# A change to a kernel

A Trainium2 kernel in Tile for eight cores. Each change is traced through the code before it is run; then its result is given, and at the end why.

## The inputs

From the reference program:

~~~python
kernel_name = 'mk_adaln_ffn_d1_seqx_r2_6b2e8a'
~~~

The reference program's inputs, by name, type and shape, before any split over the cores:

~~~text
x: bfloat16 [32, 128, 2048]
cond_128: bfloat16 [32, 128]
L0_cond_W0: bfloat16 [128, 128]
L0_cond_b0: bfloat16 [128]
L0_cond_W1: bfloat16 [128, 128]
L0_cond_b1: bfloat16 [128]
L0_cond_W2: bfloat16 [128, 8]
L0_cond_b2: bfloat16 [8]
L0_cond_weight: bfloat16 [8, 128, 128, 1]
L0_cond_bias_k: bfloat16 [8, 128]
L0_ffn_weight: bfloat16 [2048, 2048]
L0_ffn_bias: bfloat16 [2048]
L0_ffn_gate_w: bfloat16 [8, 2048]
L0_ffn_in_channel_scale: bfloat16 [8, 2048]
L0_ffn_out_channel_scale: bfloat16 [8, 2048]
~~~

## The kernel

This version passes the check below.

~~~python
import concourse.bass as bass
import concourse.tile as tile
from concourse import mybir
from concourse.masks import make_identity
from concourse.libnrt import PhysicalAddress
from concourse.kernels.custom_comms.operand import get_peer_info
from concourse.replica_groups import logical_to_physical_core_id
from contextlib import ExitStack
BF = mybir.dt.bfloat16
F32 = mybir.dt.float32
I8 = mybir.dt.int8
ACTF = mybir.ActivationFunctionType
ALU = mybir.AluOpType
AX = mybir.AxisListType
CORES = ("core_a", "core_b", "hbm")
def input_shard_spec():
    return {
        "x": (CORES, None, None),
        "cond_128": (CORES, None),
    }
def kernel(tc, ins, outs):
    nc = tc.nc
    out = outs[0].rearrange("b o h -> (b o) h")
    P = 128
    NB = 4
    H = 2048
    HC = H // P
    NJ = 4
    JW = 512
    SL = JW // 8
    E = 8
    NR = NJ * NB + 4
    NW = 8
    ND = 9
    G = 16
    HH = HC // 2
    x = ins["x"]
    W = ins["L0_ffn_weight"].rearrange("(j r q) h -> j r q h", j=NJ, r=8)
    ET = mybir.EngineType
    PE, POOL, ACT, DVE = ET.PE, ET.Pool, ET.Activation, ET.DVE
    with ExitStack() as ctx:
        const = ctx.enter_context(tc.tile_pool(name="const", bufs=1))
        work = ctx.enter_context(tc.tile_pool(name="work", bufs=2))
        ps_z = ctx.enter_context(tc.tile_pool(name="ps_z", bufs=2, space=bass.MemoryType.PSUM))
        ps_s = ctx.enter_context(tc.tile_pool(name="ps_s", bufs=2, space=bass.MemoryType.PSUM))
        ps_m = ctx.enter_context(tc.tile_pool(name="ps_m", bufs=4, space=bass.MemoryType.PSUM))
        recv = const.tile([P, NR - ND - NW, 7, JW], BF, name="recv")
        rx = nc.dram_tensor("rx_rounds", [7, ND, P, JW], BF)
        wt = const.tile([P, NJ, 2, 8, HH * SL], BF, name="wt")
        wi = const.tile([P, NJ, 2, 8, HH * SL], I8, name="wi")
        wts = const.tile([P, NJ, HC, SL], I8, name="wts")
        T1 = wi[:, 0].rearrange("p h r f -> p (h r f)").bitcast(BF).rearrange("p (r f) -> p r f", r=8)
        T2 = wi[:, 1].rearrange("p h r f -> p (h r f)").bitcast(BF).rearrange("p (r f) -> p r f", r=8)
        T4 = wi[:, 2].rearrange("p h r f -> p (h r f)").bitcast(BF).rearrange("p (r f) -> p r f", r=8)
        cc = ctx.enter_context(tc.collective(replica_groups=[list(range(8))], sems=2 * NJ + NR + 1,
                                             shared_outs=[recv[:], rx[:], wt[:], wi[:]]))
        sched = ExitStack()
        sched.enter_context(tc.manual_schedule(engines={PE, POOL, ACT, DVE}))
        def ctile(shape, dt, name):
            return const.tile(shape, dt, name=name)
        def column(v):
            return v.rearrange("(d o) -> d o", o=1)
        embT = ctile([P, NB], BF, "embT")
        W0 = ctile([P, P], BF, "W0")
        W1 = ctile([P, P], BF, "W1")
        W2 = ctile([P, E], BF, "W2")
        b01 = ctile([P, 2], BF, "b01")
        b0f = ctile([P, 1], F32, "b0f")
        b1f = ctile([P, 1], F32, "b1f")
        zero = ctile([P, 1], F32, "zero")
        warm = ctile([P, 2], F32, "warm")
        b2Pf = ctile([P, 1], F32, "b2Pf")
        b2 = ctile([P, E], BF, "b2")
        wkP = ctile([P, E, P], BF, "wkP")
        bkP = ctile([P, P], BF, "bkP")
        wn = ctile([P, H], BF, "wn")
        xs = [ctile([P, H], BF, f"x{b}") for b in range(NB)]
        fb = ctile([P, H], BF, "fb")
        sc = ctile([P, H], BF, "sc")
        oc = ctile([P, JW], BF, "oc")
        ident = ctile([P, P], BF, "ident")
        ones = ctile([P, P], BF, "ones")
        scr = xs[3]
        nc.vector.memset(scr[:, 0:JW], 0.0)
        nc.vector.memset(zero[:], 0.0)
        nc.vector.memset(ones[:], 1.0 / G)
        nc.vector.memset(bkP[:], 0.0)
        nc.vector.memset(sc[:], 0.0)
        us = [ctile([P, HC, P], BF, f"yT{b}") for b in range(NB)]
        wnb = [wn[:], us[NB - 1][:].rearrange("p c t -> p (c t)")]
        def load_w(j, eng, pid):
            k = j % 2
            eng.dma_start(out=wnb[j // 2][k * SL:(k + 1) * SL, :],
                          in_=W[j, bass.ds(pid, 1), :, :].rearrange("r q h -> (r q) h"))
        def load_fb(c0, c1):
            nc.gpsimd.dma_start(out=fb[:, c0:c1], in_=ins["L0_ffn_bias"][c0:c1].rearrange("(o k) -> o k", o=1)
                                .broadcast_to([P, c1 - c0]))
        half = H // 2
        nc.sync.dma_start(out=embT[:], in_=ins["cond_128"].rearrange("b d -> d b"),
                          allow_slow_non_contiguous=True)
        nc.scalar.dma_start(out=W0[:], in_=ins["L0_cond_W0"][:, :])
        nc.sync.dma_start(out=b01[:, 0:1], in_=column(ins["L0_cond_b0"]), allow_slow_non_contiguous=True)
        nc.scalar.dma_start(out=W1[:], in_=ins["L0_cond_W1"][:, :])
        nc.scalar.activation(warm[:, 0:1], zero[:], ACTF.Gelu)
        nc.sync.dma_start(out=b01[:, 1:2], in_=column(ins["L0_cond_b1"]), allow_slow_non_contiguous=True)
        nc.scalar.dma_start(out=xs[0][:, 0:half], in_=x[0, :, 0:half])
        pid_s = nc.sync.partition_id()
        load_w(0, nc.sync, pid_s)
        nc.scalar.dma_start(out=wkP[:], in_=ins["L0_cond_weight"].rearrange("k (g e) i u -> (k g) e (i u)", e=E))
        nc.sync.dma_start(out=xs[0][:, half:H], in_=x[0, :, half:H])
        nc.sync.dma_start(out=xs[1][:], in_=x[1])
        nc.gpsimd.dma_start(out=W2[:], in_=ins["L0_cond_W2"][:, :])
        nc.gpsimd.dma_start(out=b2[:], in_=ins["L0_cond_b2"].rearrange("(o k) -> o k", o=1).broadcast_to([P, E]))
        make_identity(nc, ident[:])
        nc.gpsimd.dma_start(out=bkP[:].rearrange("(k g) o -> k g o", g=G)[:, 0, :], in_=ins["L0_cond_bias_k"][:, :])
        nc.gpsimd.dma_start(out=sc[96:96 + E, :], in_=ins["L0_ffn_gate_w"][:, :])
        nc.gpsimd.dma_start(out=sc[0:E, :], in_=ins["L0_ffn_in_channel_scale"][:, :])
        nc.gpsimd.dma_start(out=sc[32:32 + E, :], in_=ins["L0_ffn_in_channel_scale"][:, :])
        for j in range(NJ):
            nc.gpsimd.dma_start(out=oc[32 * j:32 * j + E, :], in_=ins["L0_ffn_out_channel_scale"][:, j * JW:(j + 1) * JW])
        rpad, rT = [], []
        for i in range(2):
            rpad.append(ctile([P, 4, 32], BF, f"rpad{i}"))
            nc.gpsimd.memset(rpad[i][:], 0.0)
        for b in range(NB):
            rT.append(ctile([P, P], BF, f"rT{b}"))
        ob = [ctile([P, 2 * JW], BF, f"ob{t}") for t in range(NB)]
        Ss = [[ctile([P, HH, P], BF, f"S{i}{k}") for k in range(3)] for i in range(2)]
        pid_p = nc.gpsimd.partition_id()
        nc.vector.tensor_copy(b0f[:], b01[:, 0:1])
        nc.vector.tensor_copy(b1f[:], b01[:, 1:2])
        mask = ctile([P, G], BF, "mask")
        maskf = ctile([P, G], F32, "maskf")
        nc.vector.reduce_sum(maskf[:], ident[:].rearrange("p (k g) -> p g k", g=G), axis=AX.X)
        nc.vector.tensor_copy(mask[:], maskf[:])
        b2k = ctile([P, E], F32, "b2k")
        nc.vector.reduce_sum(b2k[:], ident[:].rearrange("p (k g) -> p k g", g=G), axis=AX.X)
        nc.vector.tensor_tensor(b2k[:], b2k[:], b2[:], ALU.mult)
        nc.vector.reduce_sum(b2Pf[:], b2k[:], axis=AX.X)
        W2r = ctile([P, E, G], BF, "W2r")
        nc.vector.tensor_copy(W2r[:], W2[:].unsqueeze(2).broadcast_to([P, E, G]))
        wps = ps_z.tile([P, JW], F32, name="wps", tag="z")
        def warm_pe(n, cols=JW):
            for _ in range(n):
                nc.tensor.matmul(wps[:, 0:cols], scr[:, 0:P], scr[:, 0:cols], start=True, stop=True)
        def mtile(name):
            return ps_m.tile([P, 512], F32, name=name, tag="m")
        def stile(name, shape, dt):
            return ps_s.tile(shape, dt, name=name, tag="s")
        warm_pe(5)
        h1p = mtile("h1p")
        nc.tensor.matmul(h1p[:, 0:NB], W0[:], embT[:], start=True, stop=True)
        h1 = ctile([P, NB], BF, "h1")
        nc.scalar.activation(h1[:], h1p[:, 0:NB], ACTF.Gelu, bias=b0f[:, 0:1])
        warm_pe(1)
        h2p = mtile("h2p")
        nc.tensor.matmul(h2p[:, 0:NB], W1[:], h1[:], start=True, stop=True)
        h2 = ctile([P, NB], BF, "h2")
        nc.scalar.activation(h2[:], h2p[:, 0:NB], ACTF.Gelu, bias=b1f[:, 0:1])
        nc.scalar.activation(warm[:, 1:2], zero[:], ACTF.Exp)
        warm_pe(2)
        attp = mtile("attp")
        lgTp = mtile("lgTp")
        for b in range(NB):
            nc.tensor.matmul(attp[:, b * E:(b + 1) * E], h2[:, b:b + 1].broadcast_to([P, P]), W2[:],
                             start=True, stop=True)
        nc.tensor.matmul(lgTp[:, 0:NB], W2r[:].rearrange("p k g -> p (k g)"), h2[:], start=True, stop=True)
        lg = ctile([P, NB, E], F32, "lg")
        nc.vector.tensor_tensor(lg[:], attp[:, 0:NB * E].rearrange("p (b k) -> p b k", k=E),
                                b2[:].unsqueeze(1).broadcast_to([P, NB, E]), ALU.add)
        mx = ctile([P, NB], F32, "mx")
        nc.vector.reduce_max(mx[:], lg[:], axis=AX.X)
        lgT = ctile([P, NB], F32, "lgT")
        nc.vector.scalar_tensor_tensor(lgT[:], lgTp[:, 0:NB], b2Pf[:, 0:1], mx[:], op0=ALU.add, op1=ALU.subtract)
        exT = ctile([P, NB], BF, "exT")
        nc.scalar.activation(exT[:], lgT[:], ACTF.Exp)
        sel = ctile([P, NB, G], BF, "sel")
        nc.vector.tensor_tensor(sel[:], mask[:].unsqueeze(1).broadcast_to([P, NB, G]),
                                exT[:].unsqueeze(2).broadcast_to([P, NB, G]), ALU.mult)
        def transpose_w(j):
            k = j % 2
            wp = stile("wp", [P, HC, SL], BF)
            for c in range(HC):
                nc.tensor.transpose(wp[:, c, :], wnb[j // 2][k * SL:(k + 1) * SL, c * P:(c + 1) * P],
                                    ident[k * SL:(k + 1) * SL, k * SL:(k + 1) * SL])
            for hh in range(2):
                cs = slice(hh * HH, (hh + 1) * HH)
                nc.scalar.activation(wts[:, j, cs, :], wp[:, cs, :], ACTF.Sign)
        def transpose_w23(h8):
            wp = stile("wp", [P, 8, P], BF)
            for c8 in range(8):
                c = 8 * h8 + c8
                nc.tensor.transpose(wp[:, c8, :], wnb[1][:, c * P:(c + 1) * P], ident[:])
            for j in (2, 3):
                nc.scalar.activation(wts[:, j, 8 * h8:8 * h8 + 8, :], wp[:, :, (j - 2) * SL:(j - 1) * SL], ACTF.Sign)
        def gather_w(j, hh):
            sem = cc.sems[2 * j + hh]
            cc.remote_dma_broadcast_einops(wi[:, j, hh], wts[:, j, hh * HH:(hh + 1) * HH, :].rearrange("p c q -> p (c q)"),
                                           remote_sem=sem, repeat="R p f -> S p R f")
            cc.wait_inc(sem, 16, acquire=[wi[:, j, hh]])
        def conv(eng, j, *quarters):
            for k in quarters:
                f = slice((k % 2) * (HH * SL // 2), (k % 2 + 1) * (HH * SL // 2))
                (nc.scalar.copy if eng is nc.scalar else eng.tensor_copy)(wt[:, j, k // 2, :, f], wi[:, j, k // 2, :, f])
        warm_pe(3)
        smp = mtile("smp")
        nc.tensor.matmul(smp[:, 0:NB], ones[:], exT[:], start=True, stop=True)
        rs = ctile([P, NB], F32, "rs")
        nc.vector.reciprocal(rs[:], smp[:, 0:NB])
        awp = ps_z.tile([P, E, NB * G], F32, name="awp", tag="z")
        for e in range(E):
            nc.tensor.matmul(awp[:, e, :], wkP[:, e, :], sel[:].rearrange("p b g -> p (b g)"), start=True, stop=True)
        aws = [ctile([P, P], BF, f"aw{b}") for b in range(NB)]
        def agg_evac(b):
            nc.vector.tensor_scalar(aws[b][:].rearrange("p (g e) -> p e g", e=E),
                                    awp[:].rearrange("p e (b g) -> p e b g", g=G)[:, :, b, :],
                                    rs[:, b:b + 1], None, op0=ALU.mult)
        att = ctile([P, NB], BF, "att")
        nc.vector.tensor_tensor(att[:], exT[:], rs[:], ALU.mult)
        agg_evac(0)
        abp = mtile("abp")
        for b in range(NB):
            nc.tensor.matmul(abp[:, b * P:(b + 1) * P], att[:, b:b + 1].broadcast_to([P, P]), bkP[:],
                             start=True, stop=True)
        ab = ctile([P, NB, P], F32, "ab")
        nc.vector.tensor_copy(ab[:].rearrange("p b t -> p (b t)"), abp[:])
        agg_evac(1)
        transpose_w(0)
        gather_w(0, 0)
        gather_w(0, 1)
        load_w(1, nc.gpsimd, pid_p)
        nc.gpsimd.dma_start(out=xs[2][:], in_=x[2])
        load_fb(0, JW)
        load_w(2, nc.gpsimd, pid_p)
        load_w(3, nc.gpsimd, pid_p)
        conv(nc.gpsimd, 0, 0, 2)
        def gate_t():
            gTp = stile("gTp", [P, HC * E], BF)
            for c in range(HC):
                nc.tensor.transpose(gTp[:, c * E:(c + 1) * E], sc[96:96 + E, c * P:(c + 1) * P],
                                    ident[96:96 + E, 96:96 + E])
            nc.vector.tensor_copy(gT[:].rearrange("p c e -> p (c e)"), gTp[:])
        gT = ctile([P, HC, E], BF, "gT")
        def y_part(b, biased_from=2, qs=(0, 2, 1, 3)):
            yT = us[b]
            for q in qs:
                yp = mtile("yp")
                biased = q >= biased_from
                if biased:
                    nc.tensor.matmul(yp[:], att[:, b:b + 1].broadcast_to([P, P]),
                                     bkP[:].unsqueeze(1).broadcast_to([P, 4, P]),
                                     start=True, stop=False, skip_group_check=True)
                for c4 in range(4):
                    c = q * 4 + c4
                    nc.tensor.matmul(yp[:, c4 * P:(c4 + 1) * P], xs[b][:, c * P:(c + 1) * P], aws[b][:],
                                     start=not biased, stop=True, skip_group_check=True)
                dst = yT[:, q * 4:(q + 1) * 4, :]
                src = yp[:].rearrange("p (c t) -> p c t", t=P)
                if biased:
                    nc.scalar.copy(dst, src)
                else:
                    nc.vector.tensor_tensor(dst, src, ab[:, b, :].unsqueeze(1).broadcast_to([P, 4, P]), ALU.add)
        def route_part(b, split=False):
            yT = us[b]
            lp = stile("lp", [P, E], F32)
            order = [q * 4 + c4 for q in (0, 2, 1, 3) for c4 in range(4)]
            for n, c in enumerate(order):
                nc.tensor.matmul(lp[:], yT[:, c, :], gT[:, c, :], start=(n == 0), stop=(n == HC - 1))
            nm = work.tile([P, 1], F32, name="nm")
            nc.vector.tensor_reduce(nm[:], lp[:], axis=AX.X, op=ALU.max, negate=True)
            re = work.tile([P, E], F32, name="re")
            rsum = work.tile([P, 1], F32, name="rsum")
            nc.scalar.activation(re[:], lp[:], ACTF.Exp, bias=nm[:, 0:1], accum_out=rsum[:, 0:1])
            rrec = work.tile([P, 1], F32, name="rrec")
            def recip():
                nc.vector.reciprocal(rrec[:], rsum[:])
            def scale():
                nc.vector.tensor_scalar(rpad[b % 2][:, :, 0:E], re[:].unsqueeze(1).broadcast_to([P, 4, E]),
                                        rrec[:, 0:1], None, op0=ALU.mult)
            if split:
                return recip, scale
            recip()
            scale()
        def r_part(b):
            rTp = stile("rTp", [P, P], BF)
            nc.tensor.transpose(rTp[:], rpad[b % 2][:].rearrange("p a b -> p (a b)"), ident[:])
            nc.vector.tensor_copy(rT[b][:], rTp[:])
        def s_mm(b):
            sp = [mtile("sp") for _ in range(4)]
            for hf in range(2):
                for c4 in range(4):
                    for g in range(2):
                        c = hf * 8 + g * 4 + c4
                        nc.tensor.matmul(sp[hf * 2 + g][:, c4 * P:(c4 + 1) * P],
                                         sc[32 * g:32 * g + E, c * P:(c + 1) * P], rT[b][32 * g:32 * g + E, :],
                                         start=True, stop=True)
            return sp
        def u_mul(b, sp, q):
            cs = slice(4 * q, 4 * q + 4)
            nc.vector.tensor_tensor(us[b][:, cs, :], us[b][:, cs, :], sp[q][:].rearrange("p (c t) -> p c t", t=P),
                                    ALU.mult)
        def s_part(b):
            sp = s_mm(b)
            for q in range(4):
                u_mul(b, sp, q)
        def o_part(t, p):
            ops = [stile("op", [P, JW], F32) for _ in range(2)]
            for k in range(2):
                j = 2 * p + k
                nc.tensor.matmul(ops[k][:], rT[t][32 * j:32 * j + E, :], oc[32 * j:32 * j + E, :], start=True, stop=True)
            for k in range(2):
                nc.scalar.copy(ob[t][:, k * JW:(k + 1) * JW], ops[k][:])
        def oscale(t, cols):
            c0 = cols.start % (2 * JW)
            return ob[t][:, c0:c0 + cols.stop - cols.start]
        zst = []
        pending = []
        def evac():
            if not pending:
                return
            t, cols, zp, added = pending.pop(0)
            w = cols.stop - cols.start
            zo = xs[t][:, cols]
            if not added:
                nc.vector.tensor_tensor(zo, zo, fb[:, cols], ALU.add)
            zm = work.tile([P, JW], BF, name="zm")
            nc.vector.tensor_tensor(zm[:, 0:w], zp[:, 0:w], oscale(t, cols), ALU.mult)
            nc.vector.tensor_tensor(zo, zm[:, 0:w], zo, ALU.add)
            zst.append((t, cols, zo))
        def main(j, t, hooks=(), added=False, at=1, r0=0, r1=8):
            hooks = dict(hooks)
            w = (r1 - r0) * SL
            cols = slice(j * JW + r0 * SL, j * JW + r1 * SL)
            zp = ps_z.tile([P, 512], F32, name="zp", tag="z")
            wv = wt[:, j].rearrange("p h r (c q) -> p h c r q", q=SL)
            for k in range(4):
                for c in range(4 * k, 4 * k + 4):
                    nc.tensor.matmul(zp[:, 0:w].rearrange("p (r q) -> p r q", q=SL), us[t][:, c, :],
                                     wv[:, c // HH, c % HH, r0:r1], start=(c == 0), stop=(c == HC - 1))
                if k == at:
                    evac()
                for f, a in hooks.get(k, ()):
                    f(*a)
            if added:
                nc.vector.tensor_tensor(xs[t][:, cols], xs[t][:, cols], fb[:, cols], ALU.add)
            pending.append((t, cols, zp, added))
        def B(j, hh):
            return wt[:, j, hh]
        def sum_s(pair):
            A1, A2 = us[2 * pair], us[2 * pair + 1]
            lo, hi = slice(0, HH), slice(HH, HC)
            S1, S2, S4 = (s[:] for s in Ss[pair])
            nc.vector.tensor_tensor(S1, A2[:, lo, :], A2[:, hi, :], ALU.add)
            nc.vector.tensor_tensor(S2, S1, A1[:, lo, :], ALU.subtract)
            nc.vector.tensor_tensor(S4, A1[:, hi, :], S2, ALU.subtract)
            nc.vector.tensor_tensor(A2[:, lo, :], A1[:, lo, :], A2[:, lo, :], ALU.subtract)
        def sum_t(p, which):
            jA, jB = 2 * p, 2 * p + 1
            o, a, b = {1: (T1, B(jB, 0), B(jA, 0)), 2: (T2, B(jB, 1), T1), 3: (B(jB, 0), B(jB, 1), B(jB, 0)),
                       4: (T4, B(jA, 1), T2)}[which]
            for h in range(2):
                r = slice(4 * h, 4 * h + 4)
                nc.vector.tensor_tensor(o[:, r], a[:, r], b[:, r], ALU.subtract)
        def add_bias(t, p):
            cols = slice(2 * p * JW, (2 * p + 2) * JW)
            nc.vector.tensor_tensor(xs[t][:, cols], xs[t][:, cols], fb[:, cols], ALU.add)
        def finish(t, cols, zin):
            w = cols.stop - cols.start
            zo = xs[t][:, cols]
            zm = work.tile([P, JW], BF, name="zm")
            nc.vector.tensor_tensor(zm[:, 0:w], zin, oscale(t, cols), ALU.mult)
            nc.vector.tensor_tensor(zo, zm[:, 0:w], zo, ALU.add)
            zst.append((t, cols, zo))
        def wino(pair, p, hooks=(), r0=0, r1=8):
            hooks = dict(hooks)
            ta, tb, jA, jB = 2 * pair, 2 * pair + 1, 2 * p, 2 * p + 1
            w = (r1 - r0) * SL
            colA = slice(jA * JW + r0 * SL, jA * JW + r1 * SL)
            colB = slice(jB * JW + r0 * SL, jB * JW + r1 * SL)
            S1, S2, S4 = (s[:] for s in Ss[pair])
            X, Y, Z = (mtile("zw") for _ in range(3))
            lo, hi = slice(0, HH), slice(HH, HC)
            P1 = work.tile([P, JW], F32, name="P1", bufs=1)
            U2 = work.tile([P, JW], F32, name="U2", bufs=1)
            U3 = work.tile([P, JW], F32, name="U3", bufs=1)
            ZF = work.tile([P, JW], F32, name="ZF", bufs=1)
            def add(o, i0, i1):
                nc.vector.tensor_tensor(o[:, 0:w], i0[:, 0:w], i1[:, 0:w], ALU.add)
            products = [(X, us[ta][:, lo], B(jA, 0)), (Y, S2, T2), (Z, S1, T1), (Y, us[tb][:, lo], B(jB, 0)),
                        (X, us[ta][:, hi], B(jA, 1)), (Z, S4, B(jB, 1)), (Y, us[tb][:, hi], T4)]
            for n, (acc, a, bm) in enumerate(products):
                bv = bm.rearrange("p r (c q) -> p c r q", q=SL)
                for c in range(HH):
                    nc.tensor.matmul(acc[:, 0:w].rearrange("p (r q) -> p r q", q=SL), a[:, c, :], bv[:, c, r0:r1],
                                     start=(n < 3 and c == 0), stop=(c == HH - 1), skip_group_check=True)
                if n == 0:
                    nc.scalar.copy(P1[:, 0:w], X[:, 0:w])
                elif n == 1:
                    add(U2, Y, P1)
                elif n == 3:
                    add(U3, Y, P1)
                    add(ZF, Z, U3)
                    finish(tb, colB, ZF[:, 0:w])
                elif n == 4:
                    finish(ta, colA, X[:, 0:w])
                elif n == 5:
                    add(ZF, Z, U2)
                    finish(ta, colB, ZF[:, 0:w])
                elif n == 6:
                    add(ZF, Y, P1)
                    finish(tb, colA, ZF[:, 0:w])
                for f, args in hooks.get(n, ()):
                    f(*args)
        gate_t()
        y_part(0)
        agg_evac(2)
        agg_evac(3)
        route_part(0)
        y_part(1, 0, (0, 1))
        r_part(0)
        s_part(0)
        conv(nc.scalar, 0, 1, 3)
        main(0, 0, {0: [(y_part, (1, 4, (2,)))], 1: [(y_part, (1, 4, (3,))), (transpose_w, (1,))],
                    2: [(route_part, (1,))], 3: [(y_part, (2, 2, (0, 2))), (r_part, (1,))]})
        gather_w(1, 0)
        gather_w(1, 1)
        nc.gpsimd.dma_start(out=xs[3][:], in_=x[3])
        load_fb(JW, H)
        y_part(2, 2, (1, 3))
        s_part(1)
        transpose_w23(0)
        gather_w(2, 0)
        gather_w(3, 0)
        conv(nc.gpsimd, 1, 0, 1)
        conv(nc.vector, 1, 2, 3)
        main(0, 1, {0: [(route_part, (2,))], 1: [(o_part, (0, 0)), (transpose_w23, (1,))], 2: [(r_part, (2,))]}, at=2)
        gather_w(2, 1)
        gather_w(3, 1)
        conv(nc.gpsimd, 2, 0, 1)
        s_part(2)
        o_part(1, 0)
        sum_t(0, 1)
        y_part(3, 4, (0, 1))
        main(1, 0, {0: [(y_part, (3, 2, (2, 3)))], 1: [(route_part, (3,)), (sum_t, (0, 2))], 2: [(r_part, (3,))]}, at=1)
        s_part(3)
        o_part(2, 0)
        conv(nc.scalar, 2, 2, 3)
        main(1, 1, {0: [(sum_s, (1,)), (o_part, (3, 0))], 1: [(conv, (nc.scalar, 3, 0, 1, 2, 3)), (sum_t, (0, 4))],
                    2: [(add_bias, (2, 0)), (add_bias, (3, 0))]}, at=0)
        def part2():
            sum_s(0)
            o_part(0, 1)
            o_part(1, 1)
        wino(1, 0, {0: [(evac, ()), (sum_t, (0, 3))], 2: [(sum_t, (1, 1))], 4: [(sum_t, (1, 2)), (part2, ())],
                    5: [(sum_t, (1, 3))], 6: [(sum_t, (1, 4))]})
        wino(0, 1, {0: [(add_bias, (0, 1)), (add_bias, (1, 1))], 4: [(o_part, (2, 1)), (o_part, (3, 1))],
                    5: [(add_bias, (2, 1)), (add_bias, (3, 1))]})
        wino(1, 1, r0=0, r1=4)
        wino(1, 1, r0=4, r1=8)
        sched.close()
        for arm in tc.SwitchCoreId([mybir.EngineType.Pool, mybir.EngineType.SP], n=128):
            me = arm.logical % 8
            base = arm.logical - me
            free = cc.sems[2 * NJ + NR]
            at = lambda r: PhysicalAddress.from_phys(
                logical_to_physical_core_id(base + r, arm.node_id_4), node_id=arm.node_id_4)
            old = wt[:, 0:2].rearrange("p j h r f -> p (j h r f)")
            start, w0 = NR - NW, 7 * JW // 2
            def land(r, w):
                if r < ND:
                    return rx[:, r, :, 0:w]
                if r < start:
                    return recv[:, r - ND, :, 0:w].rearrange("p s f -> s p f")
                k = (r - start) * w0
                return old[:, k:k + 7 * w].rearrange("p (s f) -> s p f", s=7)
            if me != 0:
                peer = get_peer_info(arm.pa, at(0))
                for r, (t, cols, zo) in enumerate(zst):
                    if r == start:
                        back = get_peer_info(at(0), arm.pa).peer_dma_mask.bit_count()
                        cc.wait_inc(free, back, block_collective=True)
                    cc.remote_dma(land(r, cols.stop - cols.start)[me - 1], zo, remote_sem=cc.sems[2 * NJ + r],
                                  pid=peer.peer_pid, routing_id=peer.peer_routing_id,
                                  dma_engine_mask=peer.peer_dma_mask)
            else:
                cc.wait_entry_barrier(synchronizes=[recv[:], rx[:]])
                for s in range(1, 8):
                    peer = get_peer_info(arm.pa, at(s))
                    cc.remote_sem_update(free, pid=peer.peer_pid, routing_id=peer.peer_routing_id,
                                         dma_engine_mask=peer.peer_dma_mask, release=[wt[:, 0:2]])
                arm_order = ExitStack()
                arm_order.enter_context(tc.manual_schedule(engines={ET.SP}))
                tot = sum(get_peer_info(at(s), arm.pa).peer_dma_mask.bit_count() for s in range(1, 8))
                for r, (t, cols, zo) in enumerate(zst):
                    nc.sync.dma_start(out=out[t * P:(t + 1) * P, cols], in_=zo)
                    o4 = out.rearrange("(s t p) h -> s t p h", s=8, p=P)[1:8, t, :, cols]
                    src = land(r, cols.stop - cols.start)
                    cc.wait_inc(cc.sems[2 * NJ + r], tot, acquire=[src])
                    if r < ND:
                        nc.sync.dma_start(out=o4, in_=src)
                    else:
                        nc.sync.dma_start(out=o4.rearrange("s p h -> p s h"), in_=src.rearrange("s p h -> p s h"))
                arm_order.close()
~~~

## The check

Each version is built for the chip and then run in the instruction-level simulator with its race detector on. The run must end, and the outputs must be finite and agree with the reference within bounds. A version can fail by a data race, a semaphore race, a deadlock, NaN or inf, wrong values, a read of memory that it has not written, or a refusal by the build. The simulator fills memory that was never written with NaN and refuses most reads of bytes that still belong to an earlier tile. Tile gives a tile its slot at its first write; tiles of one tag take their slots in the order in which the code first writes them, while other ready work may be reordered; a deadlock over slots is found when the kernel is built.

## Change 1, to the kernel above

~~~diff
--- before.py
+++ after.py
@@ -417,43 +417,38 @@
         agg_evac(3)
         route_part(0)
         y_part(1, 0, (0, 1))
+        warm_pe(1)
         r_part(0)
         s_part(0)
+        warm_pe(3)
         conv(nc.scalar, 0, 1, 3)
         main(0, 0, {0: [(y_part, (1, 4, (2,)))], 1: [(y_part, (1, 4, (3,))), (transpose_w, (1,))],
-                    2: [(route_part, (1,))], 3: [(y_part, (2, 2, (0, 2))), (r_part, (1,))]})
+                    2: [(route_part, (1,)), (y_part, (2, 2, (0, 2))), (r_part, (1,)), (y_part, (2, 2, (1, 3))),
+                        (s_part, (1,)), (o_part, (0, 0))]})
         gather_w(1, 0)
         gather_w(1, 1)
         nc.gpsimd.dma_start(out=xs[3][:], in_=x[3])
         load_fb(JW, H)
-        y_part(2, 2, (1, 3))
-        s_part(1)
         transpose_w23(0)
         gather_w(2, 0)
         gather_w(3, 0)
         conv(nc.gpsimd, 1, 0, 1)
-        conv(nc.vector, 1, 2, 3)
-        main(0, 1, {0: [(route_part, (2,))], 1: [(o_part, (0, 0)), (transpose_w23, (1,))], 2: [(r_part, (2,))]}, at=2)
+        main(0, 1, {0: [(route_part, (2,))], 1: [(transpose_w23, (1,)), (r_part, (2,))], 2: [(s_part, (2,)), (o_part, (1, 0))]}, at=0)
         gather_w(2, 1)
         gather_w(3, 1)
+        conv(nc.vector, 1, 2, 3)
         conv(nc.gpsimd, 2, 0, 1)
-        s_part(2)
-        o_part(1, 0)
-        sum_t(0, 1)
-        y_part(3, 4, (0, 1))
-        main(1, 0, {0: [(y_part, (3, 2, (2, 3)))], 1: [(route_part, (3,)), (sum_t, (0, 2))], 2: [(r_part, (3,))]}, at=1)
-        s_part(3)
-        o_part(2, 0)
+        main(0, 2, {0: [(y_part, (3, 4, (0, 1)))], 1: [(y_part, (3, 2, (2, 3)))], 3: [(route_part, (3,))]})
+        main(1, 0, {0: [(r_part, (3,))], 1: [(s_part, (3,)), (o_part, (2, 0))]}, at=2)
         conv(nc.scalar, 2, 2, 3)
-        main(1, 1, {0: [(sum_s, (1,)), (o_part, (3, 0))], 1: [(conv, (nc.scalar, 3, 0, 1, 2, 3)), (sum_t, (0, 4))],
-                    2: [(add_bias, (2, 0)), (add_bias, (3, 0))]}, at=0)
-        def part2():
-            sum_s(0)
-            o_part(0, 1)
-            o_part(1, 1)
-        wino(1, 0, {0: [(evac, ()), (sum_t, (0, 3))], 2: [(sum_t, (1, 1))], 4: [(sum_t, (1, 2)), (part2, ())],
-                    5: [(sum_t, (1, 3))], 6: [(sum_t, (1, 4))]})
-        wino(0, 1, {0: [(add_bias, (0, 1)), (add_bias, (1, 1))], 4: [(o_part, (2, 1)), (o_part, (3, 1))],
+        main(1, 1, {0: [(o_part, (3, 0))]})
+        main(0, 3)
+        conv(nc.scalar, 3, 0, 1, 2, 3)
+        main(1, 2, {0: [(sum_s, (0,))]})
+        main(1, 3, {0: [(sum_t, (1, 1)), (add_bias, (0, 1)), (add_bias, (1, 1))], 2: [(o_part, (0, 1)), (o_part, (1, 1))]})
+        evac()
+        sum_t(1, 2)
+        wino(0, 1, {0: [(sum_t, (1, 3))], 1: [(sum_t, (1, 4))], 4: [(o_part, (2, 1)), (o_part, (3, 1)), (sum_s, (1,))],
                     5: [(add_bias, (2, 1)), (add_bias, (3, 1))]})
         wino(1, 1, r0=0, r1=4)
         wino(1, 1, r0=4, r1=8)
~~~

### Trace

1. The diff, in order.
 - `warm_pe(1)` before `r_part(0)` and `warm_pe(3)` after `s_part(0)`: PE matmuls from `scr` (`xs[3][:, 0:JW]`) into `wps`, tag "z".
 - `main(0, 0)`: hook k=2 gains all of `y_part(2)`, `r_part(1)`, `s_part(1)` and `o_part(0, 0)`, touching tags "m" and "s", `us[1]`, `us[2]` and `ob[0]`.
 - `main(0, 1)`: `at=0`; gains `s_part(2)` and `o_part(1, 0)`. `conv(nc.vector, 1, 2, 3)` moves after it.
 - `main(0, 2)` is new and takes `y_part(3)` and `route_part(3)`. `main(1, 0)` takes `r_part(3)`, `s_part(3)` and `o_part(2, 0)`.
 - `main(0, 3)`, `main(1, 2)`, `main(1, 3)` and a bare `evac()` replace `wino(1, 0)` and `part2`. All `sum_t(0, ...)` and `add_bias(., 0)` go.
 - `sum_s`, `sum_t(1, ...)`, `o_part(., 1)` and `add_bias(., 1)` move into `main(1, 2)`, `main(1, 3)` and `wino(0, 1)`.

2. Does `wps` outlive a slot that tag "z" needs? First writes in order: `wps`, `awp`, then `zp` of `main(0, 0)`. `awp` is last read by `agg_evac(3)`, and `wps` is last written by `warm_pe(3)`; both precede that `zp`. Two slots hold. `scr` is memset early; `xs[3]` is overwritten by `nc.gpsimd.dma_start(out=xs[3][:], in_=x[3])`, traced after `main(0, 0)`, so Tile makes the load wait for the PE reads. `wps` is only written, with `start=True`, and matmuls complete in program order according to the Trainium skill's TensorE page. Closed.

3. Round count. Mains are (j,t) = (0,0), (0,1), (0,2), (1,0), (1,1), (0,3), (1,2), (1,3): 8 rounds, covering j = 0, 1 for every t. `wino(0, 1)` gives 4 and the two half-width `wino(1, 1)` give 8. The sum is 20 = `NR`. The last eight have width 4·64 = 256, as `w0 = 7 * JW // 2` needs; `start` = 12. Rounds 9 to 11 are full width in the three `recv` places; round 8 is the last in `rx`. The landing code still fits: 8·1792 = 14336 elements against 2·2·8·512 = 16384 in `old`.

4. Is every `pending` entry flushed, and once? `main(0, 0)` finds none. Then `main(0, 1)` evacuates (0,0); `main(0, 2)` (0,1); `main(1, 0)` (0,2) at k=2; `main(1, 1)` (1,0); `main(0, 3)` (1,1); `main(1, 2)` (0,3); `main(1, 3)` (1,2); `evac()` takes (1,3). At most two `zp` live, and each new `zp` starts after the evacuation of the one two back. No slot cycle.

5. Is `ob` right at each evacuation? `o_part(0, 0)` runs inside `main(0, 0)`, before (0,0). `o_part(1, 0)` in `main(0, 1)` k=2 precedes (0,1). `o_part(2, 0)` in `main(1, 0)` k=1 precedes (0,2) at k=2, because `at=2`. `o_part(3, 0)` in `main(1, 1)` precedes (0,3). Overwrites: `o_part(0, 1)` and `o_part(1, 1)` at `main(1, 3)` k=2 follow (1,0) and (1,1); `o_part(2, 1)` and `o_part(3, 1)` in `wino(0, 1)` n=4 follow (1,2) and (1,3). `finish` for tiles 1 and 0 starts at n=3, with `ob[1]` and `ob[0]` already new. Every scale is the intended one.

6. Is `us` ready for each main? `us[1]`: `route_part(1)`, `r_part(1)`, `s_part(1)` stand in order in `main(0, 0)` k=2, and q=0..3 were written earlier by `y_part(1, 0, (0, 1))` and hooks k=0, 1. `us[2]`: quarters (0,2) and (1,3) come in `main(0, 0)`, then route, r and s in `main(0, 1)` k=0, 1, 2, then `main(0, 2)`. `us[3]`: y in `main(0, 2)` k=0, 1, route k=3, r and s in `main(1, 0)` k=0, 1, then `main(0, 3)`.

7. `us[3]` also holds `wnb[1]`. Could `y_part(3)` overwrite weights not yet transposed? `transpose_w23(0)` stands before `main(0, 1)` and `transpose_w23(1)` is its hook k=1; `y_part(3, 4, (0, 1))` is in the following main. The first write follows the last read.

8. `sum_s` rewrites the low half of `us[2*pair+1]`. `sum_s(0)` alters `us[1]`, whose last plain use is `main(1, 1)`; it runs in `main(1, 2)`, which reads `us[2]`. `sum_s(1)` alters `us[3]`, last plainly used by `main(1, 3)`; it runs in `wino(0, 1)` n=4, which uses `Ss[0]`, `us[0]` and `us[1]`. Both precede their winos.

9. Weight transforms for p=1: `T1 = B(3,0)-B(2,0)` in `main(1, 3)` k=0; `T2 = B(3,1)-T1` before the wino; `B(3,0) = B(3,1)-B(3,0)` at n=0, read first by product n=3; `T4` at n=1, read at n=6. Products n=1 and n=2 read T2 and T1, both traced earlier. T1 was formed from the unmodified `B(3,0)`. The mains read only `wt[:, 0]` and `wt[:, 1]`, which nothing now modifies, `sum_t(0, 3)` being gone. Without p=0 transforms, are any products stale? None use p=0.

10. T1, T2 and T4 overlay `wi[:, 0..2]`. Their int8 contents must be converted first: conv 0 before `main(0, 0)`, conv 1 before `main(0, 2)`, conv 2 before `main(1, 1)`; conv 3 comes before `main(1, 2)`, so `B(3, .)` exists for `sum_t(1, 1)`. Each conv reads after `cc.wait_inc(sem, 16, acquire=...)`, so no incoming broadcast remains for those bytes. All four quarters of j=1 are converted (gpsimd 0, 1; vector 2, 3) before `main(1, 0)`.

11. Can the moved waits form a ring? POOL keeps its sequence: gathers 1, the `xs[3]` load, `load_fb(JW, H)`, gathers (2,0), (3,0), conv 1, gathers (2,1), (3,1), conv 2. The DVE conv of j=1 now stands later than gathers (2,1), (3,1), but its bytes come from gather (1,1), sent after `transpose_w(1)` in `main(0, 0)` on each peer. ACT meets `conv(nc.scalar, 2, 2, 3)` after `main(1, 0)`; gather (2,1) needs `transpose_w23(1)`, traced in `main(0, 1)`. Every wait points backwards in program order on every core.

12. Tags "m" and "s" inside hooks: `s_mm(1)` takes four m slots right after `y_part(2, 2, (1, 3))`, whose readers on DVE and ACT are traced before. `o_part` takes two s slots after `lp` and `rTp`, whose readers are also earlier. `wino` holds three m tiles and its hooks take none. Banks of an open `zp` are separate from these, so no `start=True` clears its bits.

13. Bias: `evac` adds `fb` once for j=0, 1, which replaces the removed `add_bias(2, 0)` and `add_bias(3, 0)`; `add_bias(t, 1)` appears once for each t, ahead of its `finish`. `fb[:, JW:H]` is loaded before (1,0) needs it. Each `evac` writes `xs[t]` only after `y_part(t)` has read it.

14. The release of `wt[:, 0:2]` now follows `main(1, 3)` rather than `wino(1, 0)`; `release=[wt[:, 0:2]]` names the whole region, so peers' rounds 12 to 19 land after those reads.

15. Weighing: no fault was found. The riskiest new access is the in-place `B(3,0)` rewrite at n=0 of `wino(0, 1)`, closed by product n=3 being its first reader and `sum_t(1, 1)` preceding it. The next is `ob[2]`, closed by `at=2`. The forecast is a pass.

Verdict before the run: it passes the check (chance of passing: 88 in 100).

### Result

The version passed the check.

## Why change 1 passed

A near version read memory that it had not written, or went out of bounds:

~~~text
concourse.bass_interp.WorkerFailure: Worker process crashed during simulation: 2 (exit code 1), 4 (exit code 1), 5 (exit code 1), 6 (exit code 1), 7 (exit code 1)
Worker 2 raised RuntimeError: Attempt to read data for sbuf tensor ob2_187 (id: 45) accessed memory that's uninitialized
(The other workers' errors are in this exception's `raised`, and on stderr.)
~~~

From that version to this one:

~~~diff
--- before.py
+++ after.py
@@ -440,5 +440,5 @@
         conv(nc.gpsimd, 2, 0, 1)
         main(0, 2, {0: [(y_part, (3, 4, (0, 1)))], 1: [(y_part, (3, 2, (2, 3)))], 3: [(route_part, (3,))]})
-        main(1, 0, {0: [(r_part, (3,))], 1: [(s_part, (3,)), (o_part, (2, 0))]})
+        main(1, 0, {0: [(r_part, (3,))], 1: [(s_part, (3,)), (o_part, (2, 0))]}, at=2)
         conv(nc.scalar, 2, 2, 3)
         main(1, 1, {0: [(o_part, (3, 0))]})
~~~

The weakest place is the evacuation of round (0,2). `main(0, 2)` leaves its product in `pending`; `main(1, 0)` pops it, and `evac()` multiplies it by `oscale(t, cols)`, which reads `ob[2]`. The first writer of `ob[2]` is `o_part(2, 0)`, now hook 1 of `main(1, 0)`. Within a trip, `main` tests `if k == at: evac()` before it runs `hooks.get(k, ())`. With the default `at=1`, the evacuation would be traced ahead of that write. `at=2` moves it to the next trip, so both copies into `ob[2]` come first.

The near version differs only in lacking `at=2`, and its run stopped with "sbuf tensor ob2_187 ... accessed memory that's uninitialized". The message names the buffer but not the reading instruction. In the code only `evac()` and `finish` read `ob`, and `finish` reaches tile 2 only in `wino(1, 1)`, so the read ahead of the first write is the multiply in `evac()`. The deciding rule is the code's order of `evac()` before same-trip hooks, together with the simulator's refusal of unwritten reads.

The kernel before the change had no such pairing for tile 2, which went through `wino(1, 0)`, after `o_part(2, 0)`. It had the same pairing for tile 0: `o_part(0, 0)` was hook 1 of `main(0, 1)`, which carried `at=2`. The other new evacuations also find their scale written: `ob[1]` in `main(0, 1)`, `ob[3]` in `main(1, 1)`. Behaviour on a chip was not run.

The trace in hindsight. The forecast was right. Step 5 decided it: "`main(1, 0)` k=1 precedes (0,2) at k=2, because `at=2`" is exactly the line whose absence broke the near version. Recounted: 8 mains, 4 finishes and 8 half-width finishes give 20 = `NR`; the landing area ends at 12544 + 1792 = 14336 of 16384 elements. Step 1 slips in its last bullet: `sum_t(1, 2)` stands by itself between `evac()` and `wino(0, 1)`, and the `o_part(., 1)` and `add_bias(., 1)` calls for tiles 2 and 3 were already in `wino(0, 1)`. Nothing later rests on that. Step 15 ranks the `B(3,0)` rewrite above `ob[2]`; the near run shows `ob[2]` failing once its line is missing. The pass settles for the simulator the slot, gather and weight-transform doubts of steps 2, 9, 11 and 12.

To carry over. When deferred evacuations are regrouped around hooks, check for each popped entry that the hook writing its scale tile is traced before the evacuation, including the order of the two within one loop trip.
